# A change to a kernel

A Trainium2 kernel in raw Bass. Each change is traced through the code before it is run; then its result is given, and at the end why.

## The inputs

From the reference program:

~~~python
kernel_name = 'mk_vit_tower_d1_tok_img768_r4_17024e'
~~~

The reference program's inputs, by name, type and shape:

~~~text
x: float32 [16, 3, 96, 96]
L0_tok_ln_weight: float32 [3840]
L0_tok_ln_bias: float32 [3840]
L0_tok_proj_weight: float32 [192, 3840]
L0_tok_proj_bias: float32 [192]
L0_attn_w_qkv: float32 [192, 2304]
L0_attn_scale: float32 [12]
L0_attn_w_out: float32 [768, 192]
L0_attn_b_out: float32 [192]
L0_ffn_Ws: float32 [192, 9]
L0_ffn_bs: float32 [9]
L0_ffn_W1: float32 [9, 192, 768]
L0_ffn_b1: float32 [9, 768]
L0_ffn_W2: float32 [9, 768, 192]
L0_ffn_b2: float32 [9, 192]
~~~

## The kernel

This version passes the check below. Parts that the changes do not touch are left out, as marked.

~~~python
import numpy as np
import concourse.bass as bass
from concourse import mybir
from contextlib import ExitStack
B, C, IMG, PATCH, SIDE = 16, 3, 96, 16, 6
N = SIDE * SIDE
TOK = B * N
D = 192
DH = D // 2
XL = 8
PIX = C * PATCH * 2
HALO = 4 * C * PATCH // XL
ROWS = PIX + HALO
SHIFTS = 5
PATCH_DIM = PATCH * PATCH * C * SHIFTS
HEADS, HD = 12, 64
INNER = HEADS * HD
HP = HEADS // 2
KEEP = int(N * 0.75)
assert N - 1 - KEEP == 8
PAIRS = B // 2
PT = 2 * N
EXP, FF = 9, 768
# ... lines 24 to 30 stand in the diff
def rows(t):
    return min(P, TOK - t * P)
# ... lines 33 to 39 stand in the diff
def constants():
    t = np.zeros((P, CONST_W), np.float32)
    def col(n):
        return t[:, CONST[n][0]:CONST[n][1]]
    col("ident")[:] = np.eye(P)
    col("upper")[:] = np.triu(np.ones((P, P)), 1)
    for p in range(P):
        if p % 64 < N:
            col("diag")[p, p % 64] = -BIG
# ... lines 49 to 57 stand in the diff
    cnt[:, 1:, :] += 1
    cnt[:, :-1, :] += 1
    col("count")[:PIX] = cnt.reshape(PIX, XL)
    col("count")[PIX:ROWS] = 1
    return t
def build(nc, xk, pk, ph, lnw, lnb, pb, wqkv, scale, wout, bout, ws, bs, w1, b1, w2, b2, b1c, consts, out):
    fp32 = mybir.dt.float32
    u32 = mybir.dt.uint32
    i32 = mybir.dt.int32
# ... lines 67 to 74 stand in the diff
        def sem(name):
            return ctx.enter_context(nc.semaphore(name))
        A_W = 2 * EXP * FF + EXP * FM * D
        region = sb("region", [P, A_W])
        at = 0
# ... lines 80 to 86 left out
        pw = take(SHIFTS * XL * D, "p (f s d) -> p f s d", f=SHIFTS, s=XL)
# ... lines 88 to 92 left out
        w1a = region[:, 0:EXP * FF].rearrange("p (e f) -> p e f", e=EXP)
        w1b = region[:, EXP * FF:2 * EXP * FF].rearrange("p (e f) -> p e f", e=EXP)
        w2s = region[:, 2 * EXP * FF:A_W].rearrange("p (e m d) -> p e m d", e=EXP, m=FM)
        cst = sb("cst", [P, CONST_W])
        def const(n, p0=0, p1=P):
            return cst[p0:p1, CONST[n][0]:CONST[n][1]]
        ones = sb("ones", [P, P])
        half = sb("half", [P, 1])
# ... lines 101 to 107 stand in the diff
        b1_s = sb("b1_s", [P, FM])
        scq = sb("scq", [P, HP])
        bias = sb("bias", [P, D])
# ... lines 111 to 124 stand in the diff
        work = sb("work", [P, 6912])
        at = 0
        def take2(width, shape, **kw):
            nonlocal at
            v = work[:, at:at + width].rearrange(shape, **kw)
            at += width
            return v
# ... lines 132 to 137 left out
        mx = take2(HEADS * 8, "p (h n) -> p h n", h=HEADS)
        se = take2(N, "p (h n) -> p h n", h=1)
        rowm = take2(HEADS, "p (h n) -> p h n", h=HEADS)
# ... lines 141 to 155 stand in the diff
        ls = sb("ls", [P, TT, 1])
        pr = sb("pr", [P, TT, 1])
# ... lines 158 to 160 left out
        oh = sb("oh", [P, TT, EXP])
        routed = sb("routed", [P, TT, 1])
# ... lines 163 to 169 stand in the diff
        base = sb("base", [P, 1, 8])
        rb = sb("rb", [P, TT, 8])
        rb2 = sb("rb2", [P, TT, 8])
        slot = sb("slot", [P, TT, 1])
# ... lines 174 to 184 stand in the diff
        lnw_in, cst_in, ph_in, wq_in, wo_in, small_in = (sem(f"{n}_in") for n in (
            "lnw", "cst", "halo_w", "wqkv", "wout", "small"))
        pw_in = [sem(f"pw_in{f}") for f in range(SHIFTS)]
        w1_in, w2_in, wc_in = sem("w1_in"), sem("w2_in"), sem("common_w_in")
        set_up, pads, zeroed = sem("ones_set"), sem("pads_zeroed"), sem("blocks_zeroed")
        xsum_done, sqsum_done = sem("pixel_sums"), sem("square_sums")
        mean_mm, xc_done, sq_done, var_mm, bias_mm, bias_ev = (sem(n) for n in (
            "mean_mm", "centred", "squared", "var_mm", "bias_mm", "bias_ev"))
        fold, first_w, var_ev, rs_done, proj_mm = (sem(n) for n in (
# ... lines 194 to 197 left out
        qk_mm, v_mm, s_mm, t_mm, av_mm = (sem(n) for n in (
            "qk_mm", "v_mm", "s_mm", "pT_mm", "av_mm"))
        qk_ev, v_ev, d_ev, t_ev, o_ev = (sem(n) for n in (
            "qk_ev", "v_ev", "dots_ev", "pT_ev", "oT_ev"))
        top8, dropped, se_sum, se_done, logit, rmax, shifted, expd, summed, invd, probs = (sem(n) for n in (
            "top8", "dropped", "se_sum", "se_done", "logits_ready", "row_max", "shifted", "exp_done",
            "row_sum", "row_inv", "probs_ready"))
        zeros_out = sem("zero_rows_written")
# ... lines 206 to 221 stand in the diff
        block = ctx.enter_context(nc.Block())
        @block.sync
        def _(sp):
            sp.dma_start(cst[:, :], consts).then_inc(cst_in, 16)
            for i in range(4):
                sp.dma_start(xs[0:ROWS, 2 * i:2 * i + 2], xk[:, 2 * i:2 * i + 2]).then_inc(x_in[i], 16)
            sp.dma_start(lnw_s[0:ROWS], lnw).then_inc(lnw_in, 16)
            sp.dma_start(lnb_s[0:ROWS], lnb).then_inc(lnw_in, 16)
            for f in range(SHIFTS):
                sp.dma_start(pw[0:PIX, f], pk[:, f]).then_inc(pw_in[f], 16)
                if f == 0:
                    sp.dma_start(pw[PIX:ROWS, 0], ph).then_inc(ph_in, 16)
            sp.dma_start(rowv[0:1, 0:D], pb).then_inc(small_in, 16)
            sp.dma_start(rowv[0:1, D:2 * D], bout).then_inc(small_in, 16)
            sp.dma_start(rowv[0:1, 3 * D:], bs).then_inc(small_in, 16)
            sp.dma_start(scq[:, :], scale).then_inc(small_in, 16)
            sp.dma_start(ws_s[:, :, :], ws).then_inc(small_in, 16)
            sp.dma_start(b2_s[:, :], b2).then_inc(small_in, 16)
# ... lines 240 to 251 stand in the diff
            sp.dma_start(w2s[:, 0], w2[:, 0]).then_inc(wc_in, 16)
            sp.dma_start(w1a[0:DH, 1:EXP], w1[0:DH, 1:EXP]).then_inc(w1_in, 16)
            sp.dma_start(w1b[0:DH, 1:EXP], w1[DH:D, 1:EXP]).then_inc(w1_in, 16)
# ... lines 255 to 272 stand in the diff
            pe.wait_ge(xsum_done, XL)
            for half_ in range(2):
                nc.tensor.matmul(ps[0:ROWS, half_, 0:288], ones[0:ROWS, 0:ROWS],
# ... lines 276 to 278 left out
            for f in range(SHIFTS):
                pe.wait_ge(pw_in[f], 16)
                if f == 0:
# ... lines 282 to 291 stand in the diff
            def transposes(t, ready, bank):
                pe.wait_ge(hn_done, ready)
                for k in range(2):
                    mm = nc.tensor.transpose(ps[0:DH, bank, k * P:k * P + rows(t)],
                                             hn[0:rows(t), t, k * DH:(k + 1) * DH],
                                             const("ident", 0, rows(t))[:, 0:rows(t)])
                mm.then_inc(hT_mm, 1)
            for t in range(TT):
                if t == 4:
                    pe.wait_ge(h_done, 1)
                for s in range(XL):
                    mm = nc.tensor.matmul(ps[0:rows(t), PROJ_BANK[t], 0:D],
                                          xc[0:ROWS, s, t * P:t * P + rows(t)], weff[0:ROWS, s, :],
                                          start=(s == 0), stop=(s == XL - 1))
                mm.then_inc(proj_mm, 1)
                if t == 0:
                    pe.wait_ge(sqsum_done, XL)
                    for u in range(TT):
                        mm = nc.tensor.matmul(ps[0:rows(u), 3, u:u + 1], sqsum[0:ROWS, 0, u * P:u * P + rows(u)],
# ... lines 311 to 316 stand in the diff
            pe.wait_ge(hT_ev, 2)
            transposes(3, 4, 0)
            pe.wait_ge(wq_in, 16)
            def qk(half_, m):
                for which in range(2):
                    n = (half_ * HP + m) * 2 + which
                    wait(pe, qk_ev, n - 3)
                    for k in range(2):
                        mm = nc.tensor.matmul(ps[:, (2, 3, 0, 1)[n % 4], 0:288],
# ... lines 326 to 329 left out
            def probs_T(s):
                pe.wait_ge(probs, 2 * s + 2)
                for c, bank in enumerate((0, 1, 7)):
                    for g in range(4):
                        mm = nc.tensor.transpose(ps[:, bank, g * P:(g + 1) * P],
# ... lines 335 to 346 left out
            def values(s):
                wait(pe, v_ev, s)
                for c in range(2):
                    for k in range(2):
                        for b in range(2):
                            c0 = s * PT + b * N
                            mm = nc.tensor.matmul(ps[64 * b:64 * b + 64, 2 + c, 0:384], hnT[:, k, c0:c0 + 64],
                                                  wq_s[:, k, 2 * INNER + c * 384:2 * INNER + (c + 1) * 384],
                                                  start=(k == 0), stop=(k == 1))
                mm.then_inc(v_mm, 1)
# ... lines 357 to 380 left out
            pe.wait_ge(qk_ev, 4 * HP)
            dots(2)
            values(0)
            values(1)
            for s in range(3, PAIRS + 1):
# ... lines 386 to 393 stand in the diff
            def out_proj(t):
                pe.wait_ge(o_ev, min(PAIRS, (t * P + rows(t) + PT - 1) // PT))
                wait(pe, h2_done, t - 1)
# ... lines 397 to 426 left out
            for m in range(FM):
# ... lines 428 to 431 left out
                for half_ in range(2):
                    for k, w in enumerate((w1a, w1b)):
                        mm = nc.tensor.matmul(ps[:, m % 2 * 2 + half_, 0:288], w[0:DH, 0, m * P:(m + 1) * P],
                                              xnT[:, k, half_ * 288:half_ * 288 + 288],
# ... lines 436 to 451 stand in the diff
                mm = nc.tensor.transpose(ps[0:EXP, (7 if t < 4 else 5), t % 4 * P:t % 4 * P + P], cmix[:, t, :], const("ident"))
            mm.then_inc(cT_mm, 1)
            pe.wait_ge(c1_ev, FM)
            for t in range(TT):
                if t >= 2:
                    pe.wait_ge(acc_a, t - 1)
                    pe.wait_ge(acc_b, t - 1)
                for m in range(FM):
                    mm = nc.tensor.matmul(ps[0:rows(t), t % 2, 0:D], hcT[:, m, t * P:t * P + rows(t)],
                                          w2s[:, 0, m, :], start=(m == 0), stop=(m == FM - 1))
                mm.then_inc(c2_mm, 1)
                if t == 0:
                    pe.wait_ge(cT_ev, 2)
                nc.tensor.matmul(ps[0:rows(t), 2 + t % 2, 0:D], cT[0:EXP, t, 0:rows(t)], b2_s[:, :],
                                 start=True, stop=True).then_inc(b2_mm, 1)
            pe.wait_ge(texp_done, 1)
# ... lines 468 to 537 stand in the diff
            for s in range(XL):
# ... lines 539 to 548 left out
            for half_ in range(2):
                dve.wait_ge(mean_mm, half_ + 1)
                c0 = half_ * 288
                nc.vector.scalar_tensor_tensor(
# ... lines 553 to 555 left out
                    .then_inc(xc_done, 1)
            dve.wait_ge(first_w, XL)
            for f in range(1, SHIFTS):
# ... lines 559 to 561 left out
                for s in range(XL):
                    c = f * XL + s
                    ins = nc.vector.scalar_tensor_tensor(
# ... lines 565 to 570 stand in the diff
                    nc.vector.tensor_scalar(sqsum[0:ROWS, 0, :], sq[0:ROWS, 0, :], cnt[:, 0:1], None, ALU.mult)\
                        .then_inc(sqsum_done, 1)
                else:
                    dve.wait_ge(sqsum_done, s)
                    nc.vector.scalar_tensor_tensor(out=sqsum[0:ROWS, 0, :], in0=sq[0:ROWS, s, :],
# ... lines 576 to 582 stand in the diff
                                    ALU.mult, ALU.add).then_inc(var_ev, 1)
            dve.wait_ge(rs_done, 2)
            chain = 0
            def norm(t, which, chain):
# ... lines 587 to 589 left out
                nc.vector.bn_aggr(mv[0:n, t, :], st[0:n, t, :]).then_inc(ln_chain, 1)
# ... lines 591 to 593 left out
                return chain + 2
# ... lines 595 to 601 stand in the diff
                n = rows(t)
                dve.wait_ge(proj_mm, t + 1)
                nc.vector.scalar_tensor_tensor(out=h[0:n, t, :], in0=ps[0:n, PROJ_BANK[t], 0:D],
                                               scalar=rs[0:n, t, :], in1=bias[0:n, :], op0=ALU.mult,
                                               op1=ALU.add).then_inc(h_done, 1)
# ... lines 607 to 675 left out
            def link(ins):
                nonlocal n_route
                n_route += 1
                ins.then_inc(route, 1)
                dve.wait_ge(route, n_route)
# ... lines 681 to 685 left out
            nc.vector.tensor_tensor(out=le[:, :, :], in0=lg[:, :, :], in1=lm[:, :, :].broadcast_to([P, TT, EXP]),
                                    op=ALU.subtract).then_inc(lsub, 1)
            for t in range(TT):
                ins = nc.vector.max(out=mx8[:, t, :], in_=lg[:, t, :])
            link(ins)
            for t in range(TT):
                ins = nc.vector.max_index(out=ix8[:, t, :], in_max=mx8[:, t, :], in_values=lg[:, t, :])
            link(ins)
            link(nc.vector.tensor_copy(ixf[:, :, :], ix8[:, :, 0:1]))
            nc.vector.tensor_tensor(out=oh[:, :, :], in0=ixf[:, :, :].broadcast_to([P, TT, EXP]),
# ... lines 696 to 701 stand in the diff
            link(nc.vector.reciprocal(pr[:, :, :], ls[:, :, :]))
            link(nc.vector.tensor_tensor(out=pe_w[:, :, :], in0=pr[:, :, :], in1=routed[:, :, :], op=ALU.mult))
            link(nc.vector.tensor_scalar(ome[:, :, :], pe_w[:, :, :], -1.0, 1.0, ALU.mult, ALU.add))
            nc.vector.tensor_tensor(out=cmix[:, :, 1:EXP], in0=oh[:, :, 1:EXP],
                                    in1=pe_w[:, :, :].broadcast_to([P, TT, EXP - 1]), op=ALU.mult)\
                .then_inc(cm_done, 1)
# ... lines 708 to 714 stand in the diff
            link(nc.vector.tensor_tensor(out=prod[:, :, :],
                                         in0=ntile[:, :, :].rearrange("p e o -> p o e").broadcast_to([P, 8, 8]),
                                         in1=const("tri").rearrange("p (e k) -> p e k", e=8), op=ALU.mult))
# ... lines 718 to 724 stand in the diff
            link(nc.vector.tensor_tensor(out=rb2[:, :, :], in0=rb[:, :, :], in1=oh[:, :, 1:EXP], op=ALU.mult))
# ... lines 726 to 736 stand in the diff
            dve.wait_ge(cT_mm, 1)
# ... lines 738 to 740 left out
            for t in range(TT):
                n = rows(t)
                dve.wait_ge(c2_mm, t + 1)
                nc.vector.scalar_tensor_tensor(out=acc[0:n, t, :], in0=ps[0:n, t % 2, 0:D], scalar=ome[0:n, t, :],
                                               in1=h[0:n, t, :], op0=ALU.mult, op1=ALU.add).then_inc(acc_a, 1)
                dve.wait_ge(b2_mm, t + 1)
# ... lines 747 to 781 stand in the diff
            act.wait_ge(pw_in[0], 16)
# ... lines 783 to 786 left out
            act.wait_ge(xc_done, 2)
            for s in range(XL):
                nc.scalar.activation(sq[0:ROWS, s, :], xc[0:ROWS, s, :], ACT.Square).then_inc(sq_done, 1)
            def hT_out(i, t, bank, to):
                act.wait_ge(hT_mm, i + 1)
                n = rows(t)
                nc.scalar.activation(to[:, :, t * P:t * P + n],
                                     ps[0:DH, bank, 0:2 * P].rearrange("p (k n) -> p k n", k=2)[:, :, 0:n],
                                     ACT.Copy).then_inc(hT_ev, 1)
# ... lines 796 to 848 left out
            act.wait_ge(lsub, 1)
            nc.scalar.activation(le[:, :, :], le[:, :, :], ACT.Exp).then_inc(le_exp, 1)
            for m in range(FM):
                act.wait_ge(c1_mm, m + 1)
# ... lines 853 to 884 stand in the diff
                                    op=ALU.pow).then_inc(rs_done, 1)
            nc.gpsimd.tensor_tensor(out=rs[0:64, 4, :], in0=var[0:64, 4, :], in1=half[0:64, :],
                                    op=ALU.pow).then_inc(rs_done, 1)
            def rstd(i, t):
                pool.wait_ge(ve_done, i + 1)
                n = rows(t)
                nc.gpsimd.tensor_tensor(out=rl[0:n, t, :], in0=ve[0:n, t, :], in1=half[0:n, :],
# ... lines 892 to 898 stand in the diff
                pool.wait_ge(se_done, s + 1)
                wait(pool, probs, 2 * s - 2)
                nc.gpsimd.tensor_tensor(out=rr[par], in0=se.broadcast_to([P, HEADS, N]), in1=rr[par],
                                        op=ALU.subtract).then_inc(logit, 1)
            def normalise(s, par):
                pool.wait_ge(expd, s + 1)
                pool.wait_ge(invd, s + 1)
                pool.wait_ge(logit, min(PAIRS, s + 2) if isinstance(s, int) else s + 2)
# ... lines 907 to 920 left out
            normalise(PAIRS - 1, 1)
# ... lines 922 to 942 stand in the diff
    import concourse.bacc as bacc
# ... lines 944 to 962 left out
        to = ((0, 0), (0, 1), (0, -1), (1, 0), (-1, 0))
# ... lines 964 to 970 left out
        table = np.zeros((ROWS, SHIFTS, XL), body.dtype)
# ... lines 972 to 990 left out
    arrays = {f"{k}_dram": whole(v) for k, v in arrays.items()}
# ... lines 992 to 998 stand in the diff
~~~

## The check

Each version is built for the chip and then run in the instruction-level simulator with its race detector on. The run must end, and the outputs must be finite and agree with the reference within bounds. A version can fail by a data race, a semaphore race, a deadlock, NaN or inf, wrong values, a read of memory that it has not written, or a refusal by the build. The simulator fills memory that was never written with NaN and refuses most reads of bytes that still belong to an earlier tile. The race detector takes semaphore waits and drains, with what follows from them, as order. Queue order serves between TensorE's matmuls and transposes, except in the row-tile case below; on another engine it does not order a compute instruction's write after an earlier compute instruction's read, whatever the distance. It also counts as data races, when nothing orders them, two engines on one PSUM bank and 32-partition quadrant, reads included; two matmuls from different row tiles of one tiling mode into one bank and quadrant; and two Pool instructions in which different Q7 cores both read or both write the same 16 partitions, the cores being counted from each operand's start partition. A wait on an engine's compute instruction covers its earlier compute instructions. Most reads of SBUF or PSUM bytes last written under another tensor's name are refused, padding included.

## Change 1, to the kernel above

~~~diff
--- before.py
+++ after.py
@@ -24,7 +24,12 @@
 FM = FF // 128
 P = 128
 TT = (TOK + P - 1) // P
-SEL = TOK // P + (EXP - 1)
+GS = 64
+GROUPS = (TOK + (EXP - 1) * (GS - 1)) // GS
+TILES = (GROUPS + 1) // 2
+SLOTS = TILES * P
+STEPS = (TOK + GS - 1) // GS
+ROW = D + 2
 BIG = 1e30
 EPS = 1e-5
 PROJ_BANK = (4, 5, 6, 1, 4)
@@ -33,7 +38,7 @@
 CONST = {}
 _at = 0
 for _n, _w in (("ident", P), ("upper", P), ("diag", N), ("diag_out", N), ("tri", 64), ("iota", EXP),
-               ("steps", 40), ("tile", SEL), ("spare", TT), ("count", XL)):
+               ("steps", 8 * STEPS), ("group", 2 * TILES), ("spare", TT), ("token", TT), ("count", XL)):
     CONST[_n] = (_at, _at + _w)
     _at += _w
 CONST_W = _at
@@ -49,9 +54,10 @@
             col("diag_out")[p, N - 1 - p % 64] = -3 * BIG
     col("tri")[:] = np.tril(np.ones((8, 8))).reshape(-1)
     col("iota")[:] = np.arange(EXP)
-    col("steps")[:] = np.tile(np.arange(5) * P, 8)
-    col("tile")[:] = np.arange(SEL)
-    col("spare")[:] = SEL * P + np.arange(P)[:, None] + P * np.arange(TT)
+    col("steps")[:] = np.tile(np.arange(STEPS) * GS, 8)
+    col("group")[:] = np.arange(2 * TILES)
+    col("token")[:] = np.arange(P)[:, None] + P * np.arange(TT)
+    col("spare")[:] = SLOTS + col("token")
     cnt = np.ones((C, PATCH, PATCH))
     cnt[:, :, 1:] += 1
     cnt[:, :, :-1] += 1
@@ -67,8 +73,8 @@
     ALU = mybir.AluOpType
     ACT = mybir.ActivationFunctionType
     AX = mybir.AxisListType
-    xg_dram = nc.dram_tensor("xg_scratch", (SEL * P + TT * P, D), fp32).ap()
-    yg_dram = nc.dram_tensor("yg_scratch", (SEL * P, D), fp32).ap()
+    xg_dram = nc.dram_tensor("xg_scratch", (SLOTS + TT * P, ROW), fp32).ap()
+    acc_dram = nc.dram_tensor("acc_scratch", (TOK + 1, D), fp32).ap()
     with ExitStack() as ctx:
         def sb(name, shape, dt=fp32):
             return ctx.enter_context(nc.sbuf_tensor(name, shape, dt))
@@ -101,7 +107,8 @@
         lnw_s = sb("lnw_s", [P, SHIFTS * XL])
         lnb_s = sb("lnb_s", [P, SHIFTS * XL])
         rowv = sb("rowv", [1, 3 * D + EXP])
-        wq_s = sb("wq_s", [DH, 2, 3 * INNER])
+        wq_all = sb("wq_s", [P, 6 * INNER])
+        wq_s = wq_all[0:DH, :].rearrange("p (k n) -> p k n", k=2)
         wo_s = sb("wo_s", [P, HP, D])
         ws_s = sb("ws_s", [DH, 2, EXP])
         b2_s = sb("b2_s", [EXP, D])
@@ -111,14 +118,14 @@
         var = sb("var", [P, TT, 1])
         rs = sb("rs", [P, TT, 1])
         h = sb("h", [P, TT, D])
-        hn = sb("hn", [P, TT, D])
+        hn = sb("hn", [P, TT, ROW])
         st = sb("st", [P, TT, 6])
         mv = sb("mv", [P, TT, 2])
         ve = sb("ve", [P, TT, 1])
         rl = sb("rl", [P, TT, 1])
         hnT = sb("hnT", [DH, 2, TOK + 64])
         xnT = hnT
-        qT = sb("qT", [P, HP, TOK + 64])
+        qT = sb("qT", [P, HP, TOK + 64])[:, :, :]
         kT = sb("kT", [P, HP, TOK])
         oT = kT
         hcT = oT[:, :, :]
@@ -141,15 +148,22 @@
         sums = take2(HEADS, "p (h n) -> p h n", h=HEADS)
         inv = take2(HEADS, "p (h n) -> p h n", h=HEADS)
         pblk = [sb(f"pblk{i}", [P, HEADS, P]) for i in range(2)]
+        assert at <= 5000
+        thirty2 = work[:, 5800:5800 + P]
+        bias4 = work[:, 6000:6000 + D]
+        empty = work[:, 5000:5000 + SLOTS // 2 // P * ROW].rearrange("p (a d) -> p a d", d=ROW)
         at = 0
         xg = [take2(D, "p (a d) -> p a d", a=1) for _ in range(2)]
         xT = [take2(2 * P, "p (k n) -> p k n", k=2) for _ in range(2)]
         hs = [take2(FF, "p (m n) -> p m n", m=FM) for _ in range(2)]
         hT = [take2(FF, "p (m n) -> p m n", m=FM) for _ in range(2)]
         ys = [take2(D, "p (a d) -> p a d", a=1) for _ in range(2)]
+        ag = [take2(D, "p (a d) -> p a d", a=1) for _ in range(2)]
         acc = take2(TT * D, "p (t d) -> p t d", t=TT)
-        yg = take2(TT * D, "p (t d) -> p t d", t=TT)
         cT = take2(TT * P, "p (t n) -> p t n", t=TT)
+        wb1 = [wq_all[:, i * 2 * FF:(i + 1) * 2 * FF].rearrange("p (k f) -> p k f", k=2) for i in range(2)]
+        qflat = qT.rearrange("p m n -> p (m n)")
+        wb2 = [qflat[:, i * FM * D:(i + 1) * FM * D].rearrange("p (m d) -> p m d", m=FM) for i in range(2)]
         lg = sb("lg", [P, TT, EXP])
         le = sb("le", [P, TT, EXP])
         lm = sb("lm", [P, TT, 1])
@@ -163,7 +177,8 @@
         pe_w = sb("pe_w", [P, TT, 1])
         ome = sb("ome", [P, TT, 1])
         cmix = sb("cmix", [P, TT, EXP])
-        over = sb("over", [P, 8, 5])
+        over = sb("over", [P, 8, STEPS])
+        pf = sb("pf", [P, TT + 1, 8])
         ntile = sb("ntile", [P, 8, 1])
         prod = sb("prod", [P, 8, 8])
         cum = sb("cum", [P, 8, 1])
@@ -174,11 +189,12 @@
         spare = sb("spare", [P, TT, 1])
         slot_s = sb("slot_s", [P, TT, 1])
         idx_s = sb("idx_s", [P, TT], u32)
-        idx_g = sb("idx_g", [P, TT], u32)
-        tge = sb("tge", [1, SEL, 8])
-        tex = sb("tex", [1, SEL, 1])
-        tex2 = sb("tex2", [1, SEL, 1])
-        texi = sb("texi", [1, SEL], i32)
+        tge = sb("tge", [1, 2 * TILES, 8])
+        tex = sb("tex", [1, 2 * TILES, 1])
+        tex2 = sb("tex2", [1, 2 * TILES, 1])
+        texi = sb("texi", [1, 2 * TILES], i32)
+        meta = sb("meta", [P, TILES, 2])
+        row_i = sb("row_i", [P, TILES], u32)
         nsum = sb("nsum", [P, 8, 1])
         ps = ctx.enter_context(nc.psum_tensor("ps", [P, 8, 512], fp32))
         x_in = [sem(f"x_in{i}") for i in range(4)]
@@ -206,16 +222,18 @@
         om_mm, h2_done, lg_mm, lg_ev, le_exp, route, oh_done, rank_mm, cm_done, cT_mm, cT_ev = (
             sem(n) for n in ("out_mm", "h2_done", "router_mm", "router_ev", "router_exp", "route",
                              "onehot", "rank_mm", "mix_done", "mixT_mm", "mixT_ev"))
-        sexp_in, lsub, dispatch, slots_done, texp_done, scattered = (sem(n) for n in (
-            "sexp_in", "lsub", "dispatch", "slots_done", "tile_expert", "scattered"))
+        lsub, slots_done, pf_done, texp_done, scattered = (sem(n) for n in (
+            "logits_less_max", "slots_done", "earlier_tokens", "tile_expert", "scattered"))
         c1_mm, c1_ev, c2_mm, b2_mm, acc_a, acc_b = (sem(n) for n in (
             "common1_mm", "common1_ev", "common2_mm", "b2_mm", "acc_a", "acc_b"))
         xg_in = [sem(f"xg_in{i}") for i in range(2)]
-        ys_out = [sem(f"ys_out{i}") for i in range(2)]
         xT_mm, xT_ev, f1_mm, f1_ev, f2T_mm, f2T_ev, f2_mm, y_ev = (sem(n) for n in (
             "xT_mm", "xT_ev", "up_mm", "gelu_done", "hT_mm", "hT_ev2", "down_mm", "y_ev"))
-        yg_in = [sem(f"yg_in{t}") for t in range(TT)]
-        fin, stored = sem("final"), sem("stored")
+        meta_in, rows_ready, stored, rows_out = (sem(n) for n in (
+            "meta_in", "row_numbers", "common_stored", "rows_out"))
+        ag_in = [sem(f"common_in{i}") for i in range(2)]
+        empty_set, wb1_ready, wb2_ready, bias4_mm, bias4_ev = (sem(n) for n in (
+            "empty_set", "second_up_weights", "second_down_weights", "bias4_mm", "bias4_ev"))
         def wait(eng, s, n):
             if not isinstance(n, int) or n > 0:
                 eng.wait_ge(s, n)
@@ -240,12 +258,12 @@
             sp.dma_start(b1_s[:, :], b1c).then_inc(small_in, 16)
             sp.dma_start(wq_s[:, :, :], wqkv).then_inc(wq_in, 16)
             sp.dma_start(wo_s[:, :, :], wout).then_inc(wo_in, 16)
-            sp.wait_ge(zeroed, 2)
-            zero = pblk[0][:, :, :].rearrange("p h n -> p (h n)")[:, 0:SEL // 2 * D]
+            sp.wait_ge(empty_set, 2)
             for i in range(2):
-                half_rows = SEL * P // 2
-                sp.dma_start(xg_dram[i * half_rows:(i + 1) * half_rows, :]
-                             .rearrange("(p a) d -> p (a d)", p=P), zero).then_inc(zeros_out, 16)
+                sp.dma_start(xg_dram[i * SLOTS // 2:(i + 1) * SLOTS // 2, :]
+                             .rearrange("(p a) d -> p (a d)", p=P), empty.rearrange("p a d -> p (a d)"))\
+                    .then_inc(zeros_out, 16)
+            sp.dma_start(acc_dram[TOK:TOK + 1, :], empty[0:1, 0, 0:D]).then_inc(zeros_out, 16)
             sp.wait_ge(proj_mm, TT)
             sp.dma_start(w1a[0:DH, 0], w1[0:DH, 0]).then_inc(wc_in, 16)
             sp.dma_start(w1b[0:DH, 0], w1[DH:D, 0]).then_inc(wc_in, 16)
@@ -255,18 +273,20 @@
             sp.dma_start(w1b[DH:DH + 1, :], b1).then_inc(w1_in, 16)
             sp.dma_start(w2s[:, 1:EXP], w2[:, 1:EXP]).then_inc(w2_in, 16)
             sp.wait_ge(scattered, 16 * TT)
-            def load_tile(s, par):
+            def load_tile(s):
                 wait(sp, xT_mm, s - 1)
-                sp.dma_start(xg[par][:, 0, :], xg_dram[bass.ds(s * P, P), :]).then_inc(xg_in[par], 16)
-            load_tile(0, 0)
-            load_tile(1, 1)
-            with sp.Fori(1, SEL // 2) as i:
-                for par in range(2):
-                    load_tile(2 * i + par, par)
-            for t in range(TT):
-                sp.wait_ge(fin, t + 1)
-                sp.dma_start(out[t * P:t * P + rows(t), :], acc[0:rows(t), t, :]).then_inc(stored, 16)
-            sp.wait_ge(stored, 16 * TT)
+                sp.dma_start(xg[s % 2][:, 0, :], xg_dram[s * P:(s + 1) * P, 0:D]).then_inc(xg_in[s % 2], 16)
+            load_tile(0)
+            load_tile(1)
+            sp.dma_start(meta[:, :, :], xg_dram[0:SLOTS, D:ROW].rearrange("(t p) c -> p t c", p=P))\
+                .then_inc(meta_in, 16)
+            for t in range(TT):
+                sp.wait_ge(acc_b, t + 1)
+                for to in (acc_dram, out):
+                    sp.dma_start(to[t * P:t * P + rows(t), :], acc[0:rows(t), t, :]).then_inc(stored, 16)
+            for s in range(2, TILES):
+                load_tile(s)
+            sp.wait_ge(rows_out, 16 * TILES)
         @block.tensor
         def _(pe):
             pe.wait_ge(set_up, 2)
@@ -282,10 +302,17 @@
                     pe.wait_ge(ph_in, 16)
                 n = ROWS if f == 0 else PIX
                 for s in range(XL):
-                    nc.tensor.matmul(ps[:, 2, 0:D], lnb_s[0:n, f * XL + s:f * XL + s + 1].broadcast_to([n, P]),
-                                     pw[0:n, f, s, :], start=(f == 0 and s == 0), stop=False)
+                    o = 32 * (s % 4)
+                    mm = nc.tensor.matmul(ps[o:o + 32, 2, 0:D],
+                                          lnb_s[0:n, f * XL + s:f * XL + s + 1].broadcast_to([n, 32]),
+                                          pw[0:n, f, s, :], start=(f == 0 and s < 4),
+                                          stop=(f == SHIFTS - 1 and s >= 4))
+            mm.then_inc(bias4_mm, 1)
             pe.wait_ge(small_in, 16 * 7)
-            nc.tensor.matmul(ps[:, 2, 0:D], ones[0:1, :], rowv[0:1, 0:D], start=False, stop=True)\
+            pe.wait_ge(bias4_ev, 1)
+            pe.wait_ge(xc_done, 2)
+            nc.tensor.matmul(ps[:, 0, 0:D], ones[0:1, :], rowv[0:1, 0:D], start=True, stop=False)
+            nc.tensor.matmul(ps[:, 0, 0:D], thirty2[:, :], bias4[:, :], start=False, stop=True)\
                 .then_inc(bias_mm, 1)
             pe.wait_ge(xc_done, 2)
             pe.wait_ge(fold, SHIFTS - 1)
@@ -311,6 +338,8 @@
                                               ones[0:ROWS, 0:1], start=True, stop=True)
                     mm.then_inc(var_mm, 1)
                 if t >= 2:
+                    if t == 2:
+                        pe.wait_ge(bias_ev, 1)
                     if t == 4:
                         pe.wait_ge(hT_ev, 1)
                     transposes(t - 2, t - 1, (7, 0)[t % 2])
@@ -386,8 +415,8 @@
                 if s < PAIRS:
                     dots(s)
                 probs_T(s - 3)
+                values(s - 1)
                 av(s - 3)
-                values(s - 1)
             probs_T(PAIRS - 2)
             av(PAIRS - 2)
             pe.wait_ge(wo_in, 16)
@@ -436,16 +465,12 @@
                                               start=(k == 0), stop=(k == 1))
                 mm.then_inc(c1_mm, 1)
                 if m == 3:
-                    pe.wait_ge(oh_done, 1)
-                    for t in range(TT):
-                        nc.tensor.matmul(ps[:, 6, t * 8:t * 8 + 8], const("upper"), oh[:, t, 1:EXP],
-                                         start=True, stop=(t == 0))
-                        for u in range(t):
-                            nc.tensor.matmul(ps[:, 6, t * 8:t * 8 + 8], ones[:, :], oh[:, u, 1:EXP],
-                                             start=False, stop=(u == t - 1))
-                    for u in range(TT):
-                        mm = nc.tensor.matmul(ps[:, 6, TT * 8:TT * 8 + 8], ones[:, :], oh[:, u, 1:EXP],
-                                              start=(u == 0), stop=(u == TT - 1))
+                    pe.wait_ge(pf_done, TT)
+                    for to, table, rhs, first, last in (
+                            (ps[:, 6, 0:TT * 8], const("upper"), oh[:, :, 1:EXP], True, False),
+                            (ps[:, 6, 0:TT * 8], ones[:, :], pf[:, 0:TT, :], False, True),
+                            (ps[:, 6, TT * 8:TT * 8 + 8], ones[:, :], pf[:, TT, :], True, True)):
+                        mm = nc.tensor.matmul(to, table, rhs, start=first, stop=last)
                     mm.then_inc(rank_mm, 1)
             pe.wait_ge(cm_done, 2)
             for t in range(TT):
@@ -468,70 +493,67 @@
             pe.wait_ge(w1_in, 48)
             pe.wait_ge(w2_in, 16)
             pe.wait_ge(acc_b, TT)
-            def tile_T(s, par):
-                pe.wait_ge(xg_in[par], (s // 2 + 1) * 16 if isinstance(s, int) else (s - par) * 8 + 16)
+            def tile_T(s):
+                par = s % 2
+                pe.wait_ge(xg_in[par], 16 * (s // 2 + 1))
                 wait(pe, xT_ev, s - 1)
                 for k in range(2):
                     mm = nc.tensor.transpose(ps[0:DH, (4, 7)[par], k * P:(k + 1) * P],
                                              xg[par][:, 0, k * DH:(k + 1) * DH], const("ident"))
                 mm.then_inc(xT_mm, 1)
-            def up(s, par):
-                e = pe.value_load(texi[0:1, bass.ds(s, 1)], min_val=1, max_val=EXP - 1)
+            def up(s):
+                par = s % 2
+                e = pe.value_load(texi[0:1, 2 * s:2 * s + 1], min_val=1, max_val=EXP - 1)
                 pe.wait_ge(xT_ev, s + 1)
+                pe.wait_ge(wb1_ready, s + 1)
                 wait(pe, f1_ev, s)
                 for c in range(2):
-                    nc.tensor.matmul(ps[:, c, 0:384], xT[par][0:DH, 0, :],
-                                     w1a[0:DH, bass.ds(e, 1), c * 384:(c + 1) * 384], start=True, stop=False)
-                    mm = nc.tensor.matmul(ps[:, c, 0:384], xT[par][0:DH + 1, 1, :],
-                                          w1b[0:DH + 1, bass.ds(e, 1), c * 384:(c + 1) * 384],
-                                          start=False, stop=True)
+                    cols = slice(c * 384, (c + 1) * 384)
+                    for k, (n, w) in enumerate(((DH, w1a), (DH + 1, w1b))):
+                        nc.tensor.matmul(ps[0:GS, c, 0:384], xT[par][0:n, k, 0:GS],
+                                         w[0:n, bass.ds(e, 1), cols], start=(k == 0), stop=(k == 1))
+                        mm = nc.tensor.matmul(ps[GS:P, c, 0:384], xT[par][0:n, k, GS:P],
+                                              wb1[par][0:n, k, cols], start=(k == 0), stop=(k == 1))
                 mm.then_inc(f1_mm, 1)
-            def hidden_T(s, par):
+            def hidden_T(s):
                 pe.wait_ge(f1_ev, s + 1)
                 wait(pe, f2T_ev, s)
                 for m in range(FM):
-                    mm = nc.tensor.transpose(ps[:, 2 + m // 3, m % 3 * P:(m % 3 + 1) * P], hs[par][:, m, :],
+                    mm = nc.tensor.transpose(ps[:, 2 + m // 3, m % 3 * P:(m % 3 + 1) * P], hs[s % 2][:, m, :],
                                              const("ident"))
                 mm.then_inc(f2T_mm, 1)
-            def down(s, par):
-                e = pe.value_load(texi[0:1, bass.ds(s, 1)], min_val=1, max_val=EXP - 1)
+            def down(s):
+                par = s % 2
+                e = pe.value_load(texi[0:1, 2 * s:2 * s + 1], min_val=1, max_val=EXP - 1)
                 pe.wait_ge(f2T_ev, s + 1)
+                pe.wait_ge(wb2_ready, s + 1)
                 wait(pe, y_ev, s - 1)
                 for m in range(FM):
-                    mm = nc.tensor.matmul(ps[:, 5 + par, 0:D], hT[par][:, m, :], w2s[:, bass.ds(e, 1), m, :],
+                    nc.tensor.matmul(ps[0:GS, 5 + par, 0:D], hT[par][:, m, 0:GS], w2s[:, bass.ds(e, 1), m, :],
+                                     start=(m == 0), stop=(m == FM - 1))
+                    mm = nc.tensor.matmul(ps[GS:P, 5 + par, 0:D], hT[par][:, m, GS:P], wb2[par][:, m, :],
                                           start=(m == 0), stop=(m == FM - 1))
                 mm.then_inc(f2_mm, 1)
-            def step(s, par):
-                up(s + 1, 1 - par)
-                tile_T(s + 2, par)
-                down(s - 1, 1 - par)
-                hidden_T(s, par)
-            tile_T(0, 0)
-            up(0, 0)
-            tile_T(1, 1)
-            up(1, 1)
-            tile_T(2, 0)
-            hidden_T(0, 0)
-            step(1, 1)
-            step(2, 0)
-            with pe.Fori(1, (SEL - 4) // 2) as i:
-                step(2 * i + 1, 1)
-                step(2 * i + 2, 0)
-            s = SEL - 3
-            step(s, 1)
-            s = SEL - 2
-            up(s + 1, 1)
-            down(s - 1, 1)
-            hidden_T(s, 0)
-            down(s, 0)
-            hidden_T(s + 1, 1)
-            down(s + 1, 1)
+            tile_T(0)
+            tile_T(1)
+            up(0)
+            for s in range(TILES):
+                if s + 1 < TILES:
+                    up(s + 1)
+                if s + 2 < TILES:
+                    tile_T(s + 2)
+                if s >= 1:
+                    down(s - 1)
+                hidden_T(s)
+            down(TILES - 1)
         @block.vector
         def _(dve):
             nc.vector.memset(ones[:, :], 1.0).then_inc(set_up, 1)
             nc.vector.memset(half[:, :], -0.5).then_inc(set_up, 1)
+            nc.vector.memset(thirty2[:, :], 1 / 32)
             nc.vector.memset(hnT[:, :, TOK:], 0.0)
             nc.vector.memset(qT[:, :, TOK:], 0.0)
+            nc.vector.memset(pf[:, 0, :], 0.0)
             nc.vector.memset(lg[:, :, :], 0.0).then_inc(pads, 1)
             cnt = const("count", 0, ROWS)
             dve.wait_ge(cst_in, 16)
@@ -565,6 +587,8 @@
                         out=weff[0:PIX, s, :], in0=pw[0:PIX, f, s, :], scalar=lnw_s[0:PIX, c:c + 1],
                         in1=weff[0:PIX, s, :], op0=ALU.mult, op1=ALU.add)
                 ins.then_inc(fold, 1)
+            dve.wait_ge(bias4_mm, 1)
+            nc.vector.tensor_copy(bias4[:, :], ps[:, 2, 0:D]).then_inc(bias4_ev, 1)
             for s in range(XL):
                 dve.wait_ge(sq_done, s + 1)
                 if s == 0:
@@ -576,7 +600,7 @@
                                                    scalar=cnt[:, s:s + 1], in1=sqsum[0:ROWS, 0, :],
                                                    op0=ALU.mult, op1=ALU.add).then_inc(sqsum_done, 1)
             dve.wait_ge(bias_mm, 1)
-            nc.vector.tensor_copy(bias[:, :], ps[:, 2, 0:D]).then_inc(bias_ev, 1)
+            nc.vector.tensor_copy(bias[:, :], ps[:, 0, 0:D]).then_inc(bias_ev, 1)
             dve.wait_ge(var_mm, 1)
             nc.vector.tensor_scalar(var[:, 0:4, 0], ps[:, 3, 0:4], 1.0 / PATCH_DIM, EPS, ALU.mult, ALU.add)
             nc.vector.tensor_scalar(var[0:64, 4:5, 0], ps[0:64, 3, 4:5], 1.0 / PATCH_DIM, EPS,
@@ -595,7 +619,7 @@
             def normed(t, which):
                 n = rows(t)
                 dve.wait_ge(rl_done, which * TT + t + 1)
-                nc.vector.tensor_scalar(hn[0:n, t, :], h[0:n, t, :], mv[0:n, t, 0:1], rl[0:n, t, :],
+                nc.vector.tensor_scalar(hn[0:n, t, 0:D], h[0:n, t, :], mv[0:n, t, 0:1], rl[0:n, t, :],
                                         ALU.subtract, ALU.mult).then_inc(hn_done, 1)
             dve.wait_ge(bias_ev, 1)
             for t in range(TT):
@@ -696,6 +720,11 @@
                                     in1=const("iota").unsqueeze(1).broadcast_to([P, TT, EXP]),
                                     op=ALU.is_equal).then_inc(oh_done, 1)
             dve.wait_ge(oh_done, 1)
+            nc.vector.tensor_copy(pf[:, 1, :], oh[:, 0, 1:EXP]).then_inc(pf_done, 1)
+            for t in range(1, TT):
+                dve.wait_ge(pf_done, t)
+                nc.vector.tensor_tensor(out=pf[:, t + 1, :], in0=pf[:, t, :], in1=oh[:, t, 1:EXP], op=ALU.add)\
+                    .then_inc(pf_done, 1)
             nc.vector.tensor_scalar(routed[:, :, :], oh[:, :, 0:1], -1.0, 1.0, ALU.mult, ALU.add)
             dve.wait_ge(le_exp, 1)
             link(nc.vector.tensor_reduce(ls[:, :, :], le[:, :, :], axis=AX.X, op=ALU.add))
@@ -708,7 +737,7 @@
             nc.vector.tensor_copy(cmix[:, :, 0:1], ome[:, :, :]).then_inc(cm_done, 1)
             dve.wait_ge(rank_mm, 1)
             link(nc.vector.tensor_copy(nsum[:, :, 0], ps[:, 6, TT * 8:TT * 8 + 8]))
-            link(nc.vector.tensor_tensor(out=over[:, :, :], in0=nsum[:, :, :].broadcast_to([P, 8, 5]),
+            link(nc.vector.tensor_tensor(out=over[:, :, :], in0=nsum[:, :, :].broadcast_to([P, 8, STEPS]),
                                          in1=const("steps").rearrange("p (e k) -> p e k", e=8),
                                          op=ALU.is_gt))
             link(nc.vector.tensor_reduce(ntile[:, :, :], over[:, :, :], axis=AX.X, op=ALU.add))
@@ -718,7 +747,7 @@
             link(nc.vector.tensor_reduce(cum[:, :, :], prod[:, :, :], axis=AX.X, op=ALU.add))
             link(nc.vector.tensor_tensor(out=base[:, 0, :], in0=cum[:, :, 0], in1=ntile[:, :, 0],
                                          op=ALU.subtract))
-            link(nc.vector.tensor_scalar(base[:, 0, :], base[:, 0, :], float(P), None, ALU.mult))
+            link(nc.vector.tensor_scalar(base[:, 0, :], base[:, 0, :], float(GS), None, ALU.mult))
             link(nc.vector.tensor_tensor(out=rb[:, :, :],
                                          in0=ps[:, 6, 0:TT * 8].rearrange("p (t e) -> p t e", e=8),
                                          in1=base[:, :, :].broadcast_to([P, TT, 8]), op=ALU.add))
@@ -726,11 +755,12 @@
             nc.vector.tensor_tensor(out=spare[:, :, 0], in0=oh[:, :, 0], in1=const("spare"), op=ALU.mult)
             link(nc.vector.tensor_reduce(slot[:, :, :], rb2[:, :, :], axis=AX.X, op=ALU.add))
             link(nc.vector.tensor_tensor(out=slot_s[:, :, :], in0=slot[:, :, :], in1=spare[:, :, :], op=ALU.add))
-            nc.vector.tensor_copy(idx_s[:, :], slot_s[:, :, 0])
-            nc.vector.tensor_copy(idx_g[:, :], slot[:, :, 0]).then_inc(slots_done, 1)
+            nc.vector.tensor_copy(hn[:, :, D], pr[:, :, 0]).then_inc(slots_done, 1)
+            nc.vector.tensor_copy(hn[:, :, D + 1], const("token")).then_inc(slots_done, 1)
+            nc.vector.tensor_copy(idx_s[:, :], slot_s[:, :, 0]).then_inc(slots_done, 1)
             link(nc.vector.tensor_tensor(
-                out=tge[:, :, :], in0=const("tile", 0, 1).unsqueeze(2).broadcast_to([1, SEL, 8]),
-                in1=cum[0:1, :, :].rearrange("p e o -> p o e").broadcast_to([1, SEL, 8]), op=ALU.is_ge))
+                out=tge[:, :, :], in0=const("group", 0, 1).unsqueeze(2).broadcast_to([1, 2 * TILES, 8]),
+                in1=cum[0:1, :, :].rearrange("p e o -> p o e").broadcast_to([1, 2 * TILES, 8]), op=ALU.is_ge))
             link(nc.vector.tensor_reduce(tex[:, :, :], tge[:, :, :], axis=AX.X, op=ALU.add))
             link(nc.vector.tensor_scalar(tex2[:, :, :], tex[:, :, :], float(EXP - 2), 1.0, ALU.min, ALU.add))
             nc.vector.tensor_copy(texi[:, :], tex2[:, :, 0]).then_inc(texp_done, 1)
@@ -747,35 +777,54 @@
                 dve.wait_ge(acc_a, t + 1)
                 nc.vector.tensor_tensor(out=acc[0:n, t, :], in0=ps[0:n, 2 + t % 2, 0:D], in1=acc[0:n, t, :],
                                         op=ALU.add).then_inc(acc_b, 1)
-            def xT_out(s, par):
+            def second_up(s):
+                e = dve.value_load(texi[0:1, 2 * s + 1:2 * s + 2], min_val=1, max_val=EXP - 1)
+                wait(dve, f1_mm, s - 1)
+                for k, (n, w) in enumerate(((DH, w1a), (DH + 1, w1b))):
+                    ins = nc.vector.tensor_copy(wb1[s % 2][0:n, k, :], w[0:n, bass.ds(e, 1), :])
+                ins.then_inc(wb1_ready, 1)
+            def second_down(s):
+                e = dve.value_load(texi[0:1, 2 * s + 1:2 * s + 2], min_val=1, max_val=EXP - 1)
+                wait(dve, f2_mm, s - 1)
+                nc.vector.tensor_copy(wb2[s % 2], w2s[:, bass.ds(e, 1), :, :]).then_inc(wb2_ready, 1)
+            def xT_out(s):
                 dve.wait_ge(xT_mm, s + 1)
                 wait(dve, f1_mm, s - 1)
-                nc.vector.tensor_copy(xT[par][0:DH], ps[0:DH, (4, 7)[par], 0:2 * P]
+                nc.vector.tensor_copy(xT[s % 2][0:DH], ps[0:DH, (4, 7)[s % 2], 0:2 * P]
                                       .rearrange("p (k n) -> p k n", k=2)).then_inc(xT_ev, 1)
-            def hT_out(s, par):
+            def hT_out(s):
                 dve.wait_ge(f2T_mm, s + 1)
                 wait(dve, f2_mm, s - 1)
-                nc.vector.tensor_copy(hT[par].rearrange("p (c m) n -> p c (m n)", c=2), ps[:, 2:4, 0:384])\
+                nc.vector.tensor_copy(hT[s % 2].rearrange("p (c m) n -> p c (m n)", c=2), ps[:, 2:4, 0:384])\
                     .then_inc(f2T_ev, 1)
-            for s in range(3):
-                xT_out(s, s % 2)
-            hT_out(0, 0)
-            for s in (1, 2):
-                xT_out(s + 2, s % 2)
-                hT_out(s, s % 2)
-            with dve.Fori(1, (SEL - 4) // 2) as i:
-                for j, par in ((1, 1), (2, 0)):
-                    xT_out(2 * i + j + 2, par)
-                    hT_out(2 * i + j, par)
-            xT_out(SEL - 1, 1)
-            hT_out(SEL - 3, 1)
-            hT_out(SEL - 2, 0)
-            hT_out(SEL - 1, 1)
-            for t in range(TT):
-                n = rows(t)
-                dve.wait_ge(yg_in[t], 16)
-                nc.vector.scalar_tensor_tensor(out=acc[0:n, t, :], in0=yg[0:n, t, :], scalar=pe_w[0:n, t, :],
-                                               in1=acc[0:n, t, :], op0=ALU.mult, op1=ALU.add).then_inc(fin, 1)
+            def y_out(s):
+                par = s % 2
+                dve.wait_ge(f2_mm, s + 1)
+                dve.wait_ge(ag_in[par], 16 * (s // 2 + 1))
+                wait(dve, rows_out, 16 * (s - 1))
+                nc.vector.scalar_tensor_tensor(out=ys[par][:, 0, :], in0=ps[:, 5 + par, 0:D],
+                                               scalar=meta[:, s, 0:1], in1=ag[par][:, 0, :], op0=ALU.mult,
+                                               op1=ALU.add).then_inc(y_ev, 1)
+            dve.wait_ge(texp_done, 1)
+            dve.wait_ge(w1_in, 48)
+            dve.wait_ge(w2_in, 16)
+            for s in range(2):
+                second_up(s)
+                second_down(s)
+            dve.wait_ge(meta_in, 16)
+            nc.vector.tensor_copy(row_i[:, :], meta[:, :, 1]).then_inc(rows_ready, 1)
+            xT_out(0)
+            xT_out(1)
+            for s in range(TILES):
+                if s + 2 < TILES:
+                    second_up(s + 2)
+                    xT_out(s + 2)
+                if s >= 1:
+                    y_out(s - 1)
+                hT_out(s)
+                if 1 <= s < TILES - 1:
+                    second_down(s + 1)
+            y_out(TILES - 1)
         @block.scalar
         def _(act):
             act.wait_ge(lnw_in, 32)
@@ -853,32 +902,19 @@
                 nc.scalar.activation(hcT[:, m, :].rearrange("p (a n) -> p a n", a=2),
                                      ps[:, m % 2 * 2:m % 2 * 2 + 2, 0:288], ACT.Gelu,
                                      bias=b1_s[:, m:m + 1]).then_inc(c1_ev, 1)
-            def gelu(s, par):
+            for s in range(TILES):
                 act.wait_ge(f1_mm, s + 1)
                 wait(act, f2T_mm, s - 1)
-                nc.scalar.activation(hs[par].rearrange("p (c m) n -> p c (m n)", c=2), ps[:, 0:2, 0:384],
+                nc.scalar.activation(hs[s % 2].rearrange("p (c m) n -> p c (m n)", c=2), ps[:, 0:2, 0:384],
                                      ACT.Gelu).then_inc(f1_ev, 1)
-            def y_store(s, par):
-                act.wait_ge(f2_mm, s + 1)
-                wait(act, ys_out[par], (s // 2) * 16 if isinstance(s, int) else (s - par) * 8)
-                nc.scalar.activation(ys[par][:, 0, :], ps[:, 5 + par, 0:D], ACT.Copy).then_inc(y_ev, 1)
-                act.wait_ge(y_ev, s + 1)
-                act.dma_start(yg_dram[bass.ds(s * P, P), :], ys[par][:, 0, :]).then_inc(ys_out[par], 16)
-            gelu(0, 0)
-            gelu(1, 1)
-            for s in range(2, 4):
-                gelu(s, s % 2)
-                y_store(s - 2, s % 2)
-            with act.Fori(2, SEL // 2) as i:
-                for par in range(2):
-                    gelu(2 * i + par, par)
-                    y_store(2 * i + par - 2, par)
-            y_store(SEL - 2, 0)
-            y_store(SEL - 1, 1)
         @block.gpsimd
         def _(pool):
             for i in range(2):
                 nc.gpsimd.memset(pblk[i][:, :, :], 0.0).then_inc(zeroed, 1)
+            pool.wait_ge(zeroed, 2)
+            nc.gpsimd.memset(empty[:, :, :], 0.0).then_inc(empty_set, 1)
+            pool.wait_ge(empty_set, 1)
+            nc.gpsimd.memset(empty[:, :, D + 1:ROW], float(TOK)).then_inc(empty_set, 1)
             pool.wait_ge(set_up, 2)
             pool.wait_ge(var_ev, 1)
             nc.gpsimd.tensor_tensor(out=rs[:, 0:4, 0], in0=var[:, 0:4, 0], in1=half[:, :].broadcast_to([P, 4]),
@@ -892,7 +928,7 @@
                                         op=ALU.pow).then_inc(rl_done, 1)
             for t in range(TT):
                 rstd(t, t)
-            pool.wait_ge(zeros_out, 32)
+            pool.wait_ge(zeros_out, 48)
             pool.wait_ge(cst_in, 16)
             def logits(s, par):
                 pool.wait_ge(dropped, s + 1)
@@ -922,21 +958,29 @@
             pool.wait_ge(probs, 2 * PAIRS)
             for t in range(TT):
                 rstd(TT + t, t)
-            pool.wait_ge(slots_done, 1)
+            pool.wait_ge(slots_done, 3)
             pool.wait_ge(hn_done, 2 * TT)
             for t in range(TT):
                 n = rows(t)
                 nc.gpsimd.indirect_dma_start(
                     out=xg_dram, out_offset=bass.IndirectOffsetOnAxis(ap=idx_s[0:n, t:t + 1], axis=0),
                     in_=hn[0:n, t, :], in_offset=None).then_inc(scattered, 16)
-            for par in range(2):
-                pool.wait_ge(ys_out[par], 16 * SEL // 2)
-            for t in range(TT):
-                n = rows(t)
+            pool.wait_ge(rows_ready, 1)
+            pool.wait_ge(stored, 32 * TT)
+            def common_rows(s):
+                wait(pool, y_ev, s - 1)
                 nc.gpsimd.indirect_dma_start(
-                    out=yg[0:n, t, :], out_offset=None, in_=yg_dram,
-                    in_offset=bass.IndirectOffsetOnAxis(ap=idx_g[0:n, t:t + 1], axis=0))\
-                    .then_inc(yg_in[t], 16)
+                    out=ag[s % 2][:, 0, :], out_offset=None, in_=acc_dram,
+                    in_offset=bass.IndirectOffsetOnAxis(ap=row_i[:, s:s + 1], axis=0)).then_inc(ag_in[s % 2], 16)
+            common_rows(0)
+            common_rows(1)
+            for s in range(TILES):
+                pool.wait_ge(y_ev, s + 1)
+                nc.gpsimd.indirect_dma_start(
+                    out=out, out_offset=bass.IndirectOffsetOnAxis(ap=row_i[:, s:s + 1], axis=0),
+                    in_=ys[s % 2][:, 0, :], in_offset=None).then_inc(rows_out, 16)
+                if s + 2 < TILES:
+                    common_rows(s + 2)
 def kernel(x, L0_tok_ln_weight, L0_tok_ln_bias, L0_tok_proj_weight, L0_tok_proj_bias, L0_attn_w_qkv,
            L0_attn_scale, L0_attn_w_out, L0_attn_b_out, L0_ffn_Ws, L0_ffn_bs, L0_ffn_W1, L0_ffn_b1,
            L0_ffn_W2, L0_ffn_b2):
@@ -992,7 +1036,7 @@
     nc = bacc.Bacc("TRN2", target_bir_lowering=False, num_devices=1)
     args = [nc.dram_tensor(k, v.shape, mybir.dt.from_np(v.dtype), kind="ExternalInput").ap()
             for k, v in arrays.items()]
-    out = nc.dram_tensor("out_dram", (TOK, D), mybir.dt.float32, kind="ExternalOutput").ap()
+    out = nc.dram_tensor("out_dram", (TOK + 1, D), mybir.dt.float32, kind="ExternalOutput").ap()
     build(nc, *args, out)
     r = run_bass_kernel_spmd(nc, [arrays], core_ids=[0])
-    return r.results[0]["out_dram"].reshape(B, N, D)
+    return r.results[0]["out_dram"][:TOK].reshape(B, N, D)
~~~

### Trace

1. Hunks in order.
   - Constants: 64-slot groups, TILES, SLOTS, ROW, and the tables `steps`, `group`, `token`, `spare`.
   - DRAM: `xg_scratch` gets ROW columns, and `acc_scratch` replaces `yg_scratch`.
   - SBUF: `wq_all`, `hn` of width ROW, `thirty2`, `bias4`, `empty`, `ag`, `wb1` over `wq_all`, `wb2` over `qT`, `pf`, `meta`, `row_i`.
   - Semaphores: `rows_out`, `stored`, `ag_in[2]`, `wb1_ready`, `wb2_ready`, `bias4_*`, `empty_set`, `pf_done`.
   - SP: fills, unrolled loads, `meta` load, stores to `acc_dram` and `out`.
   - PE: bias sum in four column tiles of bank 2, finished in bank 0; `values` before `av`; rank sum in three matmuls; expert tiles in two halves.
   - DVE: `pf`, slots, weight copies, `y_out`. ACT: only gelu remains. Pool: `empty`, scatter, gathers, final scatters into `out`. Output has TOK+1 rows.

2. Sizes. TOK=576, TT=5. GROUPS=(576+504)//64=16, TILES=8, SLOTS=1024, STEPS=9, ROW=194. The sum of ceil(n_e/64) over eight experts is at most 16, so all groups fit. `steps` is 72 wide and `group` 16. The largest spare row is 1024+639=1663 of 1664 rows. In `work`, `empty` is 5000..5776, `thirty2` 5800..5928, `bias4` 6000..6192. The second layout puts `ag` at 4352..4736, `acc` at 4736..5696 and `cT` at 5696..6336, inside 6912.

3. Does `acc` overwrite `empty` while the SP DMAs read it? Pool waits `zeros_out, 48` before `logits`, and `acc` is written long after attention has passed through Pool. The fill is ordered. The second `empty` memset follows `pool.wait_ge(empty_set, 1)`, and SP waits for 2.

4. Bias sum. Outputs `ps[o:o+32, 2, 0:D]` start at 0, 32, 64, 96, with `start=(f == 0 and s < 4)`: one start per quadrant, which clears only that quadrant's bits. Each quadrant holds 32 equal rows, and a 1/32 matrix over 128 rows gives the total. The `thirty2` memset has no increment, but `bias4_ev` comes later on the same engine and covers it. Bank 0 held the means; `pe.wait_ge(xc_done, 2)` frees it. Its next writer is the transpose at t=3, after `pe.wait_ge(bias_ev, 1)` at t=2. DVE reaches the bias copy after `sqsum`, which does not need that wait, so there is no cycle.

5. `values(s - 1)` before `av(s - 3)`: at s=4 it waits `v_ev` 3, that is the copy of pair 2, and `av(0)` was issued at s=3. The copy lines and the `av` body are left out, so nothing more is claimed.

6. Rank. `pf[:,1]` is oh of tile 0 and `pf[:,t+1]=pf[:,t]+oh[:,t]`, so `pf_done` ends at 1+4=5=TT. Column 0 is zero from the memset, which precedes `pf_done` on DVE. The matmuls give the triangular rank plus earlier tiles' counts, and totals in columns 40..47. The third start clears bits after the first group has finished. Values hold.

7. Scatter source. `hn[:, :, D]` takes `pr` after `link`, column D+1 takes `token`, and `slots_done` reaches 3. Pool waits for 3. Empty slots keep weight 0 and row number 576, so `meta` is fully written before its load, which follows `scattered` 80.

8. Weight copies. `second_up(s)` waits `f1_mm` s-1, so `up(s-2)` has read `wb1[s%2]`; `second_down(s)` waits `f2_mm` s-1 likewise. Destination `[n,768]` meets source `[n,1,768]`, and `[P,6,192]` meets `[P,1,6,192]`. Element counts agree; the Trainium skill does not say whether the builder insists on equal ranks, so a small build risk stays. `wb1` uses 3072 of 4608 columns, `wb2` 2304 of 3840.

9. Deadlock walk. s=0: DVE needs f1_mm 1, from `up(0)` with xT_ev 1 and wb1_ready 1. `up(1)` needs f1_ev 1. `tile_T(2)` follows and `xT_out(2)` clears. s=1: `down(0)` needs f2T_ev 1 and wb2_ready 1, both present, and `y_out(0)` needs `ag_in[0]` 16. s=3: `down(2)` needs wb2_ready 3, made at DVE s=1. Last: `down(7)` needs wb2_ready 8, made at s=6, and y_ev 6, made at s=7. No cycle appears.

10. `ag_in[par]`: `common_rows(s+2)` is issued after `y_ev` s+1, and `y_out(s)` consumed the previous count. Only one gather is in flight per semaphore, so each wait has one meaning.

11. `rows_out`: does it have that property? Pool does `pool.wait_ge(y_ev, s + 1)`, then the scatter with `.then_inc(rows_out, 16)`. Scatter 0 goes after y_ev 1, scatter 1 after y_ev 2. Before scatter 1, nothing waits for scatter 0: `y_out(1)` has `wait(dve, rows_out, 0)`, which is skipped. Then `y_out(2)` executes `rows_out >= 16` while both may be in flight. The Trainium skill's DMA page says two DMAs in flight sharing one semaphore can fill each other's count, since each comes as separate engine increments. So 16 can be met by parts of both, and `y_out(2)` may overwrite `ys[0]` while scatter 0 reads it. The middle trip, `y_out(4)` with 48, has scatter 3 in flight beside scatter 2: same fault. Only SP's wait for 128 is a full total. The removed code had `ys_out[par]`, one per slot.

12. The same scatters write row 576 of `out` for each empty slot. At least 448 of 1024 slots are empty, so neighbouring tiles nearly surely share that row, with scatter 1 unordered after scatter 0. Five unordered scatters into distinct rows of `xg_dram` stand in the passing code, so whether indirect targets are compared row by row is not shown. That would be a DRAM data race on a discarded row. Gathers from `acc_dram` only read, after `stored` 160.

13. Weighing: values, space and progress look sound. The closest fault is the shared `rows_out` count, first exposed at `y_out(2)`; next the duplicate row 576, then the rank difference in the copies. The forecast is a semaphore race on `rows_out`, with a data race on `out` as the nearest alternative.

Verdict before the run: it fails with a semaphore race (chance of passing: 32 in 100).

### Result

The version failed with a data race.

~~~text
RaceCondition: Single-core race (core 0)
WRITE(out_dram) without proper synchronization with prior op WRITE(out_dram) that updates rows_out to 16, but this WRITE only waited on rows_out >= 0. Both are SDMA packets (numbered per (queue, engine) ring, over the whole run, in the order their producers registered them): prior is packets on SWDGE queue 0 (qPoolDynamic) engines 0,1,2,3,4,5,6,7 (#7 on engine 0); current is packets on SWDGE queue 0 (qPoolDynamic) engines 0,1,2,3,4,5,6,7,8,9,10,11,12,13,14,15 (#9 on engine 0): the two DMAs spray these bytes over their engines differently (or the simulator does not know which engine moves which [cut]
Prior Instruction I-3238 :  PL DMACopy out=[dt.float32@out_dram_set:[[192, 577], [1, 192]]] in=[dt.float32@work_set+3968:[[6912, 128], [1, 192]], dt.uint32@row_i_set:[[8, 128], [1, 1]], R[Pool_last_index_3236]] queue=qPoolDynamic mode=Copy oob_is_err=True cce_op=AluOpType.bypass single_packet=False ant_dge_precooked=False  update:S[rows_out]+=16
Current Instruction I-3246 :  PL DMACopy out=[dt.float32@out_dram_set:[[192, 577], [1, 192]]] in=[dt.float32@work_set+4160:[[6912, 128], [1, 192]], dt.uint32@row_i_set+1:[[8, 128], [1, 1]], R[Pool_last_index_3244]] queue=qPoolDynamic mode=Copy oob_is_err=True cce_op=AluOpType.bypass single_packet=False ant_dge_precooked=False  update:S[rows_out]+=16
~~~

## Trying a fix

Step 12 found it: I-3238 and I-3246 are scatters 0 and 1, whose empty slots both write row 576 of the 577-row `out_dram`, with only `rows_out >= 0` between them. Each scatter must wait for all earlier ones.

~~~diff
--- before.py
+++ after.py
@@ -977,4 +977,5 @@
             for s in range(TILES):
                 pool.wait_ge(y_ev, s + 1)
+                wait(pool, rows_out, 16 * s)
                 nc.gpsimd.indirect_dma_start(
                     out=out, out_offset=bass.IndirectOffsetOnAxis(ap=row_i[:, s:s + 1], axis=0),
~~~

Scatter s now starts after `rows_out` 16*s, so writes of row 576 by different scatters are ordered, and `y_out(s)` counts only scatters that finished before the next was issued. Scatter s-2 needs only `y_ev` s-1, so no cycle arises, and SP's 128 stands. Duplicates of row 576 inside one scatter remain, on a discarded row. They, or a fault in the later expert tiles that this race hid, are the remaining risk; it looks modest. Chance of passing: 83 in 100.

The patched version passed the check.

The run confirms that the wait orders the scatters; the patched version was not run on a chip. It cures the overlap on row 576, and gives up the overlap of one scatter with the next. "Scatter s-2 needs only `y_ev` s-1" is false: `wait(pool, rows_out, 16 * s)` adds `rows_out` 16*(s-2), though still no cycle. Duplicates inside one scatter stay, on the discarded row.

## Why change 1 failed

By the Trainium skill's page "DMA: Bandwidth & Descriptors", only a wait for the full completion count of one DMA orders a later DMA's writes after its writes, even on one queue. Before the change each `yg_dram` store had its own rows, each `ys` slot its own `ys_out[par]`, and `out` got disjoint plain stores. On a chip the overlap itself is harmless: empty slots have weight 0 and gather the zero row, and the host drops row 576.

The trace in hindsight. Steps 11 and 12 both reached the missing wait, but step 13 ranked them wrongly and forecast a semaphore race. Step 12 left its finding open by asking whether indirect targets are compared row by row. Under a row comparison row 576 still overlaps, and under a whole-tensor comparison everything does, so that question could not clear the pair.

Order also favoured it. Scatters 0 and 1 conflict as soon as scatter 1 is issued, whereas the wait of step 11 is first met in `y_out(2)`.

In the patched version only one scatter is in flight, so each multiple of 16 has one meaning. Step 8's doubt about operand ranks was unfounded, since both versions built. Step 9 misplaces one increment: `y_ev` 6 comes from `y_out(5)`, which DVE reaches at s=6, not at s=7; its finding of no cycle stands. Step 12's minimum of 448 empty slots is right; tokens routed to expert 0 add more.

To carry over. When scatters send padding entries to one dummy row, treat that row as a shared destination and look for a completion wait between each scatter and the next that writes that row, even if its contents are discarded, or give the padding entries rows of their own. When two faults share a missing wait, rank the one met at the earlier instruction first.
